# Attention phase: bf16 rounding constants, first-batch context rounding moved to VectorE, and first shared-weight split moved into the phase tail

A Trainium2 kernel in raw Bass, reviewed for correctness before it was run.

## The reference

~~~python
import numpy as np
import jax
import jax.numpy as jnp
def _softmax(x, axis=-1):
    return jax.nn.softmax(x, axis=axis)
def _gelu(x):
    return jax.nn.gelu(x, approximate=True)
def _silu(x):
    return jax.nn.silu(x)
def _sigmoid(x):
    return jax.nn.sigmoid(x)
def _layernorm(x, axis=-1, eps=1e-05):
    m = jnp.mean(x, axis=axis, keepdims=True)
    v = jnp.var(x, axis=axis, keepdims=True)
    return (x - m) / jnp.sqrt(v + eps)
def _scatter_add(tgt, idx, src, axis=0):
    return tgt.at[idx].add(src)
def _segment_sum(src, seg, n):
    return jax.ops.segment_sum(src, seg, n)
kernel_name = 'mk_xattn_ffn_d1_seqx_r2_4ff449'
def setup_inputs(seed: int=0):
    np.random.seed(seed)
    _w = jnp.asarray
    def _rec_inputs():
        import jax
        import jax.numpy as jnp
        _rk = jax.random.key(seed)
        x = -7.109e-05 + 0.9999 * jax.random.normal(jax.random.fold_in(_rk, 1), (4, 1024, 1024), jnp.float32)
        _lenS = 1024 - jax.random.randint(jax.random.fold_in(_rk, 7), (4,), 0, max(1, 1024 // 4) + 1, jnp.int32)
        _lenS2 = 1024 - jax.random.randint(jax.random.fold_in(_rk, 8), (4,), 0, max(1, 1024 // 4) + 1, jnp.int32)
        _ctx_2048P = jax.random.normal(jax.random.fold_in(_rk, 11), (4, 16, 1024), jnp.float32)
        _ctx_2048c = jax.random.dirichlet(jax.random.fold_in(_rk, 511), 0.3 * jnp.ones((16,), jnp.float32), (4, 1024))
        _ctx_2048t = jnp.einsum('bsk,bkd->bsd', _ctx_2048c, _ctx_2048P)
        _ctx_2048t = _ctx_2048t * jax.lax.rsqrt(jnp.mean(jnp.square(_ctx_2048t)) + 1e-12) * 0.953939
        ctx_2048 = -3.05549e-07 + 0.0199987 * (_ctx_2048t + 0.3 * jax.random.normal(jax.random.fold_in(_rk, 611), (4, 1024, 1024), jnp.float32))
        return (x, ctx_2048)
    x, ctx_2048 = _rec_inputs()
    def _L0_xattn_setup():
        import jax, jax.numpy as jnp
        import numpy as np
        FP8_MAX = 448.0
        ACT_EPS = 0.0001
        W_EPS = 1e-06
        BLK = 128
        def quant_dequant_act_1x128(x):
            E, M, K = x.shape
            xb = x.reshape(E, M, K // BLK, BLK)
            amax = jnp.max(jnp.abs(xb), axis=-1, keepdims=True)
            safe = jnp.maximum(amax, ACT_EPS)
            q = (xb * (FP8_MAX / safe)).astype(jnp.float8_e4m3fn)
            return (q.astype(jnp.float32) * (safe / FP8_MAX)).reshape(E, M, K)
        def quant_dequant_weight_128x128(w):
            E, N, K = w.shape
            wb = w.reshape(E, N // BLK, BLK, K // BLK, BLK)
            amax = jnp.max(jnp.abs(wb), axis=(2, 4), keepdims=True)
            safe = jnp.maximum(amax, W_EPS)
            q = (wb * (FP8_MAX / safe)).astype(jnp.float8_e4m3fn)
            return (q.astype(jnp.float32) * (safe / FP8_MAX)).reshape(E, N, K)
        key = jax.random.key(seed)
        kx, kw = jax.random.split(key)
        E, M, K, N = (8, 2048, 1024, 1024)
        x = jax.random.normal(kx, (E, M, K), dtype=jnp.float32)
        weight = jax.random.normal(kw, (E, N, K), dtype=jnp.float32) * 0.02
        return {'x': x, 'weight': weight}
    _L0_xattn_all = _L0_xattn_setup()
    _L0_xattn_in = {k: v for k, v in _L0_xattn_all.items() if k in ()}
    del _L0_xattn_all
    def _L0_ffn_setup():
        import jax, jax.numpy as jnp
        import numpy as np
        B, S, H = (2, 1024, 1024)
        E, G, TKG, K = (32, 8, 4, 8)
        I, SI = (512, 1024)
        ROUTED_SCALE = 2.5
        def _moe_forward(hidden_states, router_w, router_bias, w_gate, w_up, w_down, sw_gate, sw_up, sw_down):
            x = hidden_states.reshape(-1, H)
            T = x.shape[0]
            logits = x.astype(jnp.float32) @ router_w.astype(jnp.float32)
            scores = jax.nn.sigmoid(logits)
            scores_grouped = (scores + router_bias).reshape(T, G, E // G)
            top2, _ = jax.lax.top_k(scores_grouped, 2)
            group_scores = top2.sum(-1)
            _, top_groups = jax.lax.top_k(group_scores, TKG)
            mask = jnp.ones((T, G), bool).at[jnp.arange(T)[:, None], top_groups].set(False)
            masked = jnp.where(mask[:, :, None], 0.0, scores_grouped).reshape(T, E)
            _, top_k_index = jax.lax.top_k(masked, K)
            tkw = jnp.take_along_axis(scores, top_k_index, axis=-1)
            tkw = tkw / tkw.sum(-1, keepdims=True)
            tkw = (tkw * ROUTED_SCALE).astype(hidden_states.dtype)
            flat_idx = top_k_index.reshape(-1)
            sort_idx = jnp.argsort(flat_idx)
            xs = jnp.repeat(x, K, axis=0)[sort_idx]
            group_sizes = jnp.bincount(flat_idx, length=E).astype(jnp.int32)
            gate = jax.lax.ragged_dot(xs, w_gate, group_sizes)
            up = jax.lax.ragged_dot(xs, w_up, group_sizes)
            down = jax.lax.ragged_dot(jax.nn.silu(gate) * up, w_down, group_sizes)
            unsort = jnp.argsort(sort_idx)
            routed = (down[unsort].reshape(T, K, H) * tkw[..., None]).sum(axis=1)
            shared = jax.nn.silu(x @ sw_gate) * (x @ sw_up) @ sw_down
            return (routed + shared).reshape(hidden_states.shape)
        key = jax.random.key(seed)
        ks = jax.random.split(key, 9)
        def w(k, shape, fan_in):
            return jax.random.normal(k, shape, jnp.float32) / np.float32(np.sqrt(fan_in))
        return dict(hidden_states=jax.random.normal(ks[0], (B, S, H), jnp.float32), router_w=w(ks[1], (H, E), H), router_bias=jnp.zeros((E,), jnp.float32), w_gate=w(ks[2], (E, H, I), H), w_up=w(ks[3], (E, H, I), H), w_down=w(ks[4], (E, I, H), I), sw_gate=w(ks[5], (H, SI), H), sw_up=w(ks[6], (H, SI), H), sw_down=w(ks[7], (SI, H), SI))
    _L0_ffn_all = _L0_ffn_setup()
    _L0_ffn_in = {k: v for k, v in _L0_ffn_all.items() if k in ('router_w', 'router_bias', 'w_gate', 'w_up', 'w_down', 'sw_gate', 'sw_up', 'sw_down')}
    del _L0_ffn_all
    return {'x': x, 'ctx_2048': ctx_2048, 'L0_ffn_router_w': _L0_ffn_in['router_w'], 'L0_ffn_router_bias': _L0_ffn_in['router_bias'], 'L0_ffn_w_gate': _L0_ffn_in['w_gate'], 'L0_ffn_w_up': _L0_ffn_in['w_up'], 'L0_ffn_w_down': _L0_ffn_in['w_down'], 'L0_ffn_sw_gate': _L0_ffn_in['sw_gate'], 'L0_ffn_sw_up': _L0_ffn_in['sw_up'], 'L0_ffn_sw_down': _L0_ffn_in['sw_down']}
def reference(x, ctx_2048, L0_ffn_router_w, L0_ffn_router_bias, L0_ffn_w_gate, L0_ffn_w_up, L0_ffn_w_down, L0_ffn_sw_gate, L0_ffn_sw_up, L0_ffn_sw_down):
    import jax
    import jax.numpy as jnp
    def _L0_xattn_ref(x, weight):
        import jax, jax.numpy as jnp
        import numpy as np
        FP8_MAX = 448.0
        ACT_EPS = 0.0001
        W_EPS = 1e-06
        BLK = 128
        def quant_dequant_act_1x128(x):
            E, M, K = x.shape
            xb = x.reshape(E, M, K // BLK, BLK)
            amax = jnp.max(jnp.abs(xb), axis=-1, keepdims=True)
            safe = jnp.maximum(amax, ACT_EPS)
            q = (xb * (FP8_MAX / safe)).astype(jnp.float8_e4m3fn)
            return (q.astype(jnp.float32) * (safe / FP8_MAX)).reshape(E, M, K)
        def quant_dequant_weight_128x128(w):
            E, N, K = w.shape
            wb = w.reshape(E, N // BLK, BLK, K // BLK, BLK)
            amax = jnp.max(jnp.abs(wb), axis=(2, 4), keepdims=True)
            safe = jnp.maximum(amax, W_EPS)
            q = (wb * (FP8_MAX / safe)).astype(jnp.float8_e4m3fn)
            return (q.astype(jnp.float32) * (safe / FP8_MAX)).reshape(E, N, K)
        xq = quant_dequant_act_1x128(x)
        wq = quant_dequant_weight_128x128(weight)
        return jnp.einsum('emk,enk->emn', xq, wq)
    def _L0_ffn_ref(hidden_states, router_w, router_bias, w_gate, w_up, w_down, sw_gate, sw_up, sw_down):
        import jax, jax.numpy as jnp
        import numpy as np
        B, S, H = (2, 1024, 1024)
        E, G, TKG, K = (32, 8, 4, 8)
        I, SI = (512, 1024)
        ROUTED_SCALE = 2.5
        def _moe_forward(hidden_states, router_w, router_bias, w_gate, w_up, w_down, sw_gate, sw_up, sw_down):
            x = hidden_states.reshape(-1, H)
            T = x.shape[0]
            logits = x.astype(jnp.float32) @ router_w.astype(jnp.float32)
            scores = jax.nn.sigmoid(logits)
            scores_grouped = (scores + router_bias).reshape(T, G, E // G)
            top2, _ = jax.lax.top_k(scores_grouped, 2)
            group_scores = top2.sum(-1)
            _, top_groups = jax.lax.top_k(group_scores, TKG)
            mask = jnp.ones((T, G), bool).at[jnp.arange(T)[:, None], top_groups].set(False)
            masked = jnp.where(mask[:, :, None], 0.0, scores_grouped).reshape(T, E)
            _, top_k_index = jax.lax.top_k(masked, K)
            tkw = jnp.take_along_axis(scores, top_k_index, axis=-1)
            tkw = tkw / tkw.sum(-1, keepdims=True)
            tkw = (tkw * ROUTED_SCALE).astype(hidden_states.dtype)
            flat_idx = top_k_index.reshape(-1)
            sort_idx = jnp.argsort(flat_idx)
            xs = jnp.repeat(x, K, axis=0)[sort_idx]
            group_sizes = jnp.bincount(flat_idx, length=E).astype(jnp.int32)
            gate = jax.lax.ragged_dot(xs, w_gate, group_sizes)
            up = jax.lax.ragged_dot(xs, w_up, group_sizes)
            down = jax.lax.ragged_dot(jax.nn.silu(gate) * up, w_down, group_sizes)
            unsort = jnp.argsort(sort_idx)
            routed = (down[unsort].reshape(T, K, H) * tkw[..., None]).sum(axis=1)
            shared = jax.nn.silu(x @ sw_gate) * (x @ sw_up) @ sw_down
            return (routed + shared).reshape(hidden_states.shape)
        return _moe_forward(hidden_states, router_w, router_bias, w_gate, w_up, w_down, sw_gate, sw_up, sw_down)
    x = x + _L0_xattn_ref(_layernorm(x, axis=-1), ctx_2048)
    x = x + _L0_ffn_ref(_layernorm(x, axis=-1), L0_ffn_router_w, L0_ffn_router_bias, L0_ffn_w_gate, L0_ffn_w_up, L0_ffn_w_down, L0_ffn_sw_gate, L0_ffn_sw_up, L0_ffn_sw_down)
    return x
_drawn_inputs = setup_inputs
def setup_inputs(seed=0):
    import zlib
    import numpy as np
    out = dict(_drawn_inputs(seed))
    spreads = {'L0_ffn_router_bias': (0.0, 0.1)}
    factors = {}
    for name, (base, spread) in spreads.items():
        noise = np.random.default_rng([zlib.crc32(name.encode()), seed]).standard_normal(out[name].shape)
        drawn = base * np.exp(spread * noise) if base else spread * noise
        out[name] = jnp.asarray(drawn.astype(out[name].dtype))
    for name, factor in factors.items():
        out[name] = (out[name] * factor).astype(out[name].dtype)
    return out
~~~

## The kernel before

This version passed the check below.

Parts that the change does not touch are left out, as marked.

~~~python
import concourse.bass as bass
from concourse import mybir
from contextlib import ExitStack
F32 = mybir.dt.float32
F32R = mybir.dt.float32r
BF16 = mybir.dt.bfloat16
I32 = mybir.dt.int32
U32 = mybir.dt.uint32
ALU = mybir.AluOpType
ACT = mybir.ActivationFunctionType
AX_X = mybir.AxisListType.X
RMAX = bass.bass_isa.ReduceOp.max
P = 128
B, S, H = 4, 1024, 1024
T = B * S
TT = T // P
BT = S // P
KB = H // P
E, G, TOPG, TOPK = 32, 8, 4, 8
EG = E // G
I = 512
IB = I // P
SH = 2
LN_EPS, ACT_EPS, W_EPS, FP8_MAX = 1e-5, 1e-4, 1e-6, 448.0
ROUTED_SCALE = 2.5
SHT = SH * TT
RT = (T * TOPK + (P - 1) * E) // P + 1
NT = SHT + RT
LT = NT + 3
NE = SH + E
CH = KB * I
PARTS = 4
CP = CH // PARTS
MT = 3 * P
MAGIC = 1.5 * 2.0 ** 23
LOG2E, LN2_HI, LN2_LO = 1.4426950408889634, 0.693145751953125, 1.42860677e-06
EXP_C = [1.0, 1 / 2, 1 / 6, 1 / 24, 1 / 120, 1 / 720, 1 / 5040]
TAKEN = -3.0e38
ROUTE_STEPS = 20
COUNT_TILE = 14
COUNT_PAIR = COUNT_TILE // 2
assert NT % 2 == 0 and NT <= MT - 1 and IB * H == CH
def xattn_moe_program(nc, x, ctx_in, router_w, router_b, w_gate, w_up, w_down, sw_gate, sw_up, sw_down, out):
    x_rows = x.rearrange("b s h -> (b s) h")
    ctx_rows = ctx_in.rearrange("b s h -> (b s) h")
    tokens = nc.dram_tensor("tokens", [T + P, H], F32, kind="Internal").ap()
    slots = nc.dram_tensor("slots", [P * LT, 2], I32, kind="Internal").ap()
    tile_sets = nc.dram_tensor("tile_sets", [2, MT], I32, kind="Internal").ap()
    with ExitStack() as stack:
        def sb(name, shape, dt=F32):
            return stack.enter_context(nc.sbuf_tensor(name, shape, dt))
        def sem(name):
            return stack.enter_context(nc.semaphore(name))
# ... lines 54 to 98 left out
        bank = [stack.enter_context(nc.psum_tensor(f"bank{n}", [P, 512], F32)) for n in range(8)]
# ... lines 100 to 168 left out
        s_y = sem("s_y")
        block = stack.enter_context(nc.Block())
        v3 = lambda ap, a, b: ap.rearrange("p (a b) -> p a b", a=a, b=b)
        ctxT_hi = w_hi.rearrange("p c n -> p (c n)")[:, CH:CH + KB * S].rearrange("p (k n) -> p k n", k=KB)
        ctxT_lo = w_lo.rearrange("p c n -> p (c n)")[:, CH:CH + KB * S].rearrange("p (k n) -> p k n", k=KB)
        wide = lambda n: scr[:, n, :]
        NP = TT * TOPK
        slot_f = scr[:, 4, 0:NP].rearrange("p (i k) -> p i k", k=TOPK)
        slot_rows = scr[:, 4, NP:2 * NP].bitcast(I32)
        picks = scr[:, 4, 2 * NP:4 * NP].bitcast(I32).rearrange("p (n two) -> p n two", two=2)
        slot_i = scr[:, 0, 0:2 * NP].bitcast(I32).rearrange("p (a n) -> p a n", a=2)
        raw_rows = w_raw.rearrange("p c n -> p (c n)").rearrange("p (r n) -> p r n", n=H)
        cin = raw_rows[:, 0:4, :].rearrange("p r n -> p (r n)")
        xin = raw_rows[:, 4:8, :].rearrange("p r n -> p (r n)")
        quot = [raw_rows[:, 8 + n, :] for n in range(2)]
        step = raw_rows[:, 10, :]
        cstep = raw_rows[:, 11, :]
        cq = sel_e
        qT = scr[:, 3:7, :].rearrange("p r n -> p (r n)").bitcast(BF16)
        def ring(buf, t):
            at = ((t.q * 2 + t.off % 4) % 4) * H
            return buf[:, bass.ds(at, H)]
        class At:
            def __init__(self, b, q, off):
                self.bv, self.bo = b
                self.q, self.off = q, off
                self.n = off % 2
            def lag(self, n):
                return At((self.bv, self.bo), self.q, self.off - n)
            def next_batch(self):
                return At((self.bv, self.bo + 1), self.q, self.off)
            def real(self):
                return not isinstance(self.bv, int) or 0 <= self.bo * BT + self.off < TT
            def count(self, per=1, more=0):
                return self.bv * (BT * per) + self.q * (2 * per) + ((self.bo * BT + self.off) * per + more)
            def half(self, per, more=0):
                return self.bv * (BT // 2 * per) + self.q * per + ((self.bo * (BT // 2) + self.off // 2) * per + more)
            def batch(self, per, more=0):
                return self.bv * per + ((self.bo + self.off // BT) * per + more)
            def within(self, per):
                return self.q * (2 * per) + (self.off % BT) * per
        def after(eng, s, n):
            if not isinstance(n, int) or n > 0:
                eng.wait_ge(s, n)
        def phase_a(eng, step_of):
            def batch(b):
                for j in range(4):
                    step_of(At(b, 0, j))
                with eng.Fori(0, 2) as q:
                    step_of(At(b, q, 4))
                    step_of(At(b, q, 5))
            batch((0, -1))
            batch((0, 0))
            with eng.Fori(0, B - 2) as b:
                batch((b, 1))
            batch((0, B - 1))
            for j in range(4):
                step_of(At((0, B), 0, j))
        @block.sync
        def _(sp):
            sp.dma_start(rw[:], router_w.rearrange("(k p) e -> p k e", p=P)).then_inc(s_rw, 16)
            sp.dma_start(bias[:], router_b.partition_broadcast(P)).then_inc(s_rw, 16)
            def loads(t):
                c = t.next_batch()
                if c.real():
                    after(sp, s_cround, c.count(1, -3))
                    sp.sem_inc(s_passed)
                    after(sp, s_cin[c.n], c.half(16))
                    sp.sem_inc(s_passed)
                    sp.dma_start(ring(cin, c), ctx_rows[bass.ds(c.count(P), P), :]).then_inc(s_cin[c.n], 16)
                if t.real():
                    after(sp, s_x1, t.count(1, -3))
                    sp.sem_inc(s_passed)
                    after(sp, s_xin[t.n], t.half(16))
                    sp.sem_inc(s_passed)
                    sp.dma_start(ring(xin, t), x_rows[bass.ds(t.count(P), P), :]).then_inc(s_xin[t.n], 16)
            phase_a(sp, loads)
            def chunk(c, s):
                return w_raw[:, c, :].rearrange("p (k n) -> p k n", n=s)
            for s in range(SH):
                for c, src in enumerate((sw_gate, sw_up, sw_down)):
                    if s == 0:
                        sp.wait_ge(*((s_cround, TT), (s_x1, TT), (s_qT, 2 * TT))[c])
                    else:
                        sp.wait_ge(s_wlo, PARTS * (3 * (s - 1) + c + 1))
                    if c < 2:
                        sp.dma_start(chunk(c, I), src[:, s * I:(s + 1) * I].rearrange("(k p) n -> p k n", p=P)).then_inc(s_raw[c], 16)
                    else:
                        sp.dma_start(chunk(c, H), src[s * I:(s + 1) * I, :].rearrange("(k p) n -> p k n", p=P)).then_inc(s_raw[c], 16)
            with sp.Fori(0, E) as e:
                for c, src in enumerate((w_gate, w_up, w_down)):
                    sp.wait_ge(s_wlo, e * (3 * PARTS) + PARTS * (3 * (SH - 1) + c + 1))
                    rows = src.rearrange("e k n -> (e k) n")[bass.ds(e * src.shape[1], src.shape[1]), :]
                    sp.dma_start(chunk(c, src.shape[2]), rows.rearrange("(k p) n -> p k n", p=P)).then_inc(s_raw[c], 16)
        @block.gpsimd
        def _(pool):
# ... lines 265 to 286 left out
            pool.affine_select(out=tri[:], in_=tri[:], compare_op=ALU.is_gt, fill=0.0,
                               base=0, pattern=[[1, P]], channel_multiplier=-1).then_inc(s_const, 1)
            pool.dma_start(slots.rearrange("(p t) two -> p (t two)", p=P), scr[:, 1, 0:2 * LT].bitcast(I32)).then_inc(s_init, 16)
            pool.dma_start(tokens[T:T + P, :], wide(0)).then_inc(s_init, 16)
            pool.dma_start(out[T:T + P, :], wide(0)).then_inc(s_init, 16)
            pool.wait_ge(s_init, 48)
            def pool_step(t):
                c = t.next_batch()
                if c.real():
                    pool.wait_ge(s_amax, c.count(1, 1))
                    after(pool, s_cinv, c.count(1, -1))
                    pool.sem_inc(s_passed)
                    pool.partition_all_reduce(amax_all[c.n][:], amax_c[:], P, RMAX).then_inc(s_amax_all, 1)
                c = c.lag(1)
                if c.real():
                    row = ring(cin, c)
                    pool.wait_ge(s_cstep, c.count(1, 1))
                    pool.sem_inc(s_passed)
                    pool.tensor_tensor(row, row, cstep, ALU.add).then_inc(s_csum, 1)
                    pool.wait_ge(s_csum, c.count(1, 1))
                    after(pool, s_cT, c.count(1))
                    pool.sem_inc(s_passed)
                    pool.tensor_tensor(cq[:], row, cstep, ALU.subtract).then_inc(s_cround, 1)
                z = t.lag(3)
                if z.real():
                    pool.wait_ge(s_norm, z.count(1, 1))
                    pool.sem_inc(s_passed)
                    pool.dma_start(tokens[bass.ds(z.count(P), P), :], wide(1)).then_inc(s_norm_st, 16)
                if t.real():
                    pool.wait_ge(s_scaled, t.count(1, 1))
                    pool.tensor_tensor(quot[t.n], quot[t.n], step, ALU.add).then_inc(s_zq, 1)
                    pool.wait_ge(s_zq, t.count(1, 1))
                    pool.tensor_tensor(quot[t.n], quot[t.n], step, ALU.subtract).then_inc(s_round, 1)
                z = t.lag(2)
                if z.real():
                    pool.wait_ge(s_x1, z.count(1, 1))
                    pool.sem_inc(s_passed)
                    pool.dma_start(out[bass.ds(z.count(P), P), :], row_out_t[z.n]).then_inc(s_x1_st[z.n], 16)
            phase_a(pool, pool_step)
            slot_tiles = slots.rearrange("(p t) two -> p t two", p=P)
            def load_idx(dst, t, done):
                pool.dma_start(dst[:], slot_tiles[:, bass.ds(t, 1), :].rearrange("p t two -> p (t two)")).then_inc(done, 16)
            def gather(n):
                pool.indirect_dma_start(out=row_in_t[n], out_offset=None, in_=tokens[:, :],
                                        in_offset=bass.IndirectOffsetOnAxis(ap=idx_g[n][:, 0:1].bitcast(U32), axis=0)).then_inc(s_gath[n], 16)
            def tile_step(it, n):
                pool.wait_ge(s_idx_g[n], it * 16 + 32)
                pool.wait_ge(s_xT, it * 4 + (2 * n + 2))
                pool.sem_inc(s_passed)
                gather(n)
                pool.wait_ge(s_gath[1 - n], it * 16 + (16 + 16 * n))
# ... lines 338 to 348 left out
                pool.indirect_dma_start(out=out[:, :], out_offset=bass.IndirectOffsetOnAxis(ap=idx_s[n][:, 0:1].bitcast(U32), axis=0),
                                        in_=row_out_t[n], in_offset=None, compute_op=ALU.add).then_inc(s_add[n], 16)
                pool.wait_ge(s_add[n], it * 16 + 16)
                pool.sem_inc(s_passed)
# ... lines 353 to 375 left out
            with pool.Fori(0, TT // 2) as i:
                for h in range(2):
                    after(pool, s_slot_st, i * (32 * TOPK) + h * (16 * TOPK))
                    pool.tensor_copy(stage_rows[:], slot_rows[:, bass.ds(i * (2 * TOPK) + h * TOPK, TOPK)]).then_inc(s_stage, 1)
                    pool.tensor_copy(stage_picks[:], picks.rearrange("p n two -> p (n two)")[:, bass.ds(i * (4 * TOPK) + h * (2 * TOPK), 2 * TOPK)]).then_inc(s_stage, 1)
                    pool.wait_ge(s_stage, i * 4 + (2 * h + 2))
                    pool.sem_inc(s_passed)
                    for k in range(TOPK):
                        pool.indirect_dma_start(out=slots[:, :], out_offset=bass.IndirectOffsetOnAxis(ap=stage_rows[:, k:k + 1].bitcast(U32), axis=0),
                                                in_=stage_picks[:, 2 * k:2 * k + 2], in_offset=None).then_inc(s_slot_st, 16)
                    tile_step(i + first, h)
            with pool.Fori(first + TT // 2, SHT // 2 - 2) as it:
                for n in range(2):
                    tile_step(it, n)
            pool.wait_ge(s_slot_st, 16 * TOPK * TT)
            pairs = pool.value_load(pairs_i[0:1, 0:1], min_val=SHT // 2 + 1, max_val=NT // 2)
            with pool.Fori(SHT // 2 - 2, NT // 2) as it:
                with pool.If(it < pairs):
                    for n in range(2):
                        tile_step(it, n)
            for s, more in ((s_add[0], 0), (s_add[1], 0), (s_idx_g[0], 32), (s_idx_g[1], 16), (s_idx_s[0], 16), (s_idx_s[1], 16), (s_gath[0], 16), (s_gath[1], 16)):
                pool.wait_ge(s, pairs * 16 + more)
                pool.sem_inc(s_passed)
        @block.scalar
        def _(act):
            def root(k, t):
                act.wait_ge(s_var[k], t.count(1, 1))
                act.activation(sd[k][:], sm[k][:, 0:1], ACT.Sqrt).then_inc(s_sqrt[k], 1)
            def context_hi(t, h):
                after(act, s_prod, t.batch(2 * BT, h - 1))
                after(act, s_cqT, t.batch(BT, BT // 2 * (h + 1)))
                for k in range(KB):
                    for i in range(4 * h, 4 * h + 4):
                        ins = act.activation(ctxT_hi[:, k, i * P:(i + 1) * P], qT[:, (i * KB + k) * P:(i * KB + k + 1) * P],
                                             ACT.Copy, scale=cscale[:, i * KB + k:i * KB + k + 1])
                    ins.then_inc(s_chi, 1)
            def context_quotient(c):
                if c.real():
                    act.wait_ge(s_cinv, c.count(1, 1))
                    for k in range(KB):
                        part = ring(cin, c)[:, k * P:(k + 1) * P]
                        ins = act.activation(part, part, ACT.Copy, scale=cinv[:, 1, k:k + 1])
                    ins.then_inc(s_cquot, 1)
            def act_step(t):
                c = t.next_batch()
                if t.real():
                    root(0, t)
                z = t.lag(3)
                if z.real():
                    act.wait_ge(s_root, z.count(1, 1))
                    after(act, s_norm_st, z.count(16))
                    after(act, s_nT, z.count(2))
                    act.activation(wide(1), row_out_t[z.n], ACT.Identity, bias=sm[1][:, 5:6], scale=sm[1][:, 4:5]).then_inc(s_norm, 1)
                if c.off != 0:
                    context_quotient(c)
                z = t.lag(1)
                if z.real():
                    after(act, s_prod, z.count(2))
                    for h in range(2):
                        act.wait_ge(s_qT, z.count(2, h + 1))
                        act.activation(xT_hi[:, 4 * h:4 * h + 4, :], v3(bank[h][:], 4, P), ACT.Copy).then_inc(s_qhi, 1)
                z = t.lag(4)
                if z.real():
                    act.wait_ge(s_logit, z.count(1, 1))
                    act.activation(wide(0)[:, bass.ds(z.count(E), E)], bank[4][:, 0:E], ACT.Copy).then_inc(s_logit_s, 1)
                z = t.lag(3)
                if z.real():
                    after(act, s_logit, z.count(1))
                    for h in range(2):
                        act.wait_ge(s_nT, z.count(2, h + 1))
                        act.activation(wide(2)[:, h * 512:(h + 1) * 512], bank[2 + h][:], ACT.Copy).then_inc(s_nTs, 1)
                z = c.lag(2)
                if z.real():
                    act.wait_ge(s_cT, z.count(1, 1))
                    after(act, s_clo, z.batch(2 * KB))
                    act.activation(qT[:, bass.ds(z.within(H), H)], bank[5][:].bitcast(BF16), ACT.Copy).then_inc(s_cqT, 1)
                if t.real() and t.off == 1:
                    context_hi(t, 1)
                z = t.lag(2)
                if z.real():
                    root(1, z)
                if t.real():
                    act.wait_ge(s_round, t.count(1, 1))
                    for k in range(KB):
                        ins = act.activation(quot[t.n][:, k * P:(k + 1) * P], quot[t.n][:, k * P:(k + 1) * P], ACT.Copy, scale=qscale[t.n][:, 2, k:k + 1])
                    ins.then_inc(s_back, 1)
                if t.real() and t.off == 0:
                    context_hi(t, 0)
                if c.off == 0:
                    context_quotient(c)
            phase_a(act, act_step)
            def split_hi(c, loaded):
                act.wait_ge(s_raw[c], loaded)
                for s in range(PARTS):
                    part = slice(s * CP, (s + 1) * CP)
                    act.activation(w_hi[:, c, part], w_raw[:, c, part], ACT.Copy).then_inc(s_whi, 1)
            def gathered_hi(k):
                for c in range(2):
                    act.wait_ge(s_xT, k * 2 + (c + 1))
                    act.activation(xT_hi[:, 4 * c:4 * c + 4, :], v3(bank[c][:], 4, P), ACT.Copy).then_inc(s_xhi, 1)
            split_hi(0, 16)
            act.wait_ge(s_prod, 2 * TT)
            for c in (1, 2):
                split_hi(c, 16)
            gathered_hi(0)
            def tile(it, n):
                t = it * 2 + n
                last = act.value_load(tile_row[0:1, 1, bass.ds(t, 1)], min_val=0, max_val=1)
                set_no = act.value_load(tile_row[0:1, 0, bass.ds(t, 1)], min_val=0, max_val=NE - 1)
                act.wait_ge(s_gate, t + 1)
                act.wait_ge(s_h, t * 2)
                act.activation(silu[:], bank[2][:], ACT.Silu).then_inc(s_silu, 1)
                with act.If(last > 0):
                    split_hi(0, set_no * 16 + 32)
                for u in range(2):
                    act.wait_ge(s_hT, t * 2 + (u + 1))
                    act.activation(hT_hi[:, 2 * u:2 * u + 2, :], v3(bank[5][:, 0:256], 2, P), ACT.Copy).then_inc(s_hhi, 1)
                act.wait_ge(s_up, t * 2 + 2)
                gathered_hi(t + 1)
                with act.If(last > 0):
                    split_hi(1, set_no * 16 + 32)
                    act.wait_ge(s_down, t * 2 + 2)
                    split_hi(2, set_no * 16 + 32)
                for c in range(2):
                    act.wait_ge(s_down, t * 2 + (c + 1))
# ... lines 501 to 518 left out
        def _(v):
            chain = [None, 0, 0]
            def start(s, before):
                chain[:] = [s, before, 0]
            def link(ins):
                chain[2] += 1
                ins.then_inc(chain[0], 1)
                v.wait_ge(chain[0], chain[1] + chain[2])
            def moments(src, k):
                v.bn_stats(stats[k][:, 0, :], src[:, 0:512])
                link(v.bn_stats(stats[k][:, 1, :], src[:, 512:1024]))
                v.sem_inc(s_passed)
                link(v.bn_aggr(mv[k][:], stats[k].rearrange("p a b -> p (a b)")))
                v.tensor_scalar(sm[k][:, 0:1], mv[k][:, 1:2], LN_EPS, None, ALU.add).then_inc(s_var[k], 1)
            def inverse_root(k):
                m = sm[k]
                link(v.reciprocal(m[:, 1:2], sd[k][:]))
                link(v.scalar_tensor_tensor(m[:, 2:3], m[:, 1:2], m[:, 0:1], m[:, 1:2], ALU.mult, ALU.mult))
                link(v.tensor_scalar(m[:, 3:4], m[:, 2:3], -0.5, 1.5, ALU.mult, ALU.add))
                link(v.tensor_tensor(m[:, 4:5], m[:, 3:4], m[:, 1:2], ALU.mult))
            def rounding_step(dst, src):
                link(v.tensor_scalar(dst.bitcast(U32), src.bitcast(U32), 0x7F800000, None, ALU.bitwise_and))
                return v.tensor_scalar(dst, dst, 2.0 ** -6, 1.5 * 2.0 ** 20, ALU.max, ALU.mult)
            K_CS, K_C, K_Q, K_P, K_R = 1, 2, 13, 2, 4
            def context_lo(t, h):
                for k in range(KB):
                    v.wait_ge(s_chi, t.batch(2 * KB, KB * h + k + 1))
                    for i in range(4 * h, 4 * h + 4):
                        ins = v.scalar_tensor_tensor(ctxT_lo[:, k, i * P:(i + 1) * P], qT[:, (i * KB + k) * P:(i * KB + k + 1) * P],
                                                     cscale[:, i * KB + k:i * KB + k + 1], ctxT_hi[:, k, i * P:(i + 1) * P].bitcast(F32),
                                                     ALU.mult, ALU.subtract)
                    ins.then_inc(s_clo, 1)
            def context_scales(c):
                if c.real():
                    start(s_dve_ctx, c.count(K_C))
                    v.wait_ge(s_amax_all, c.count(1, 1))
                    link(v.tensor_scalar(cinv[:, 0, :], amax_all[c.n][:], W_EPS, None, ALU.max))
                    link(v.reciprocal(cinv[:, 1, :], cinv[:, 0, :]))
                    v.tensor_scalar(cscale[:, bass.ds(c.within(KB), KB)], cinv[:, 0, :], 1.0 / FP8_MAX, None, ALU.mult)
                    v.tensor_scalar(cinv[:, 1, :], cinv[:, 1, :], FP8_MAX, None, ALU.mult).then_inc(s_cinv, 1)
                    assert chain[2] == K_C, chain
            def dve_step(t):
                c = t.next_batch()
                if c.real():
                    v.wait_ge(s_cin[c.n], c.half(16, 16))
                    after(v, s_amax_all, c.count(1))
                    v.tensor_reduce(amax_c[:], v3(ring(cin, c), KB, P), AX_X, ALU.max, apply_absolute_value=True).then_inc(s_amax, 1)
                z = c.lag(1)
                if z.real():
                    start(s_dve_cs, z.count(K_CS))
                    v.wait_ge(s_cquot, z.count(1, 1))
                    after(v, s_cround, z.count(1))
                    rounding_step(cstep, ring(cin, z)).then_inc(s_cstep, 1)
                    assert chain[2] == K_CS, chain
                if t.real():
                    start(s_dve_q, t.count(K_Q))
                    v.wait_ge(s_xin[t.n], t.half(16, 16))
                    moments(ring(xin, t), 0)
                    mine = list(chain)
                if c.off != 0:
                    context_scales(c)
                z = t.lag(3)
                if z.real():
                    start(s_dve_r, z.count(K_R))
                    v.wait_ge(s_sqrt[1], z.count(1, 1))
                    after(v, s_norm, z.count(1))
                    inverse_root(1)
                    v.scalar_tensor_tensor(sm[1][:, 5:6], mv[1][:, 0:1], -1.0, sm[1][:, 4:5], ALU.mult, ALU.mult).then_inc(s_root, 1)
                    assert chain[2] == K_R, chain
                if t.real():
# ... lines 589 to 591 left out
                    inverse_root(0)
                    after(v, s_qT, t.count(2, -2))
                    link(v.tensor_scalar(q, ring(xin, t), mv[0][:, 0:1], sm[0][:, 4:5], ALU.subtract, ALU.mult))
                    link(v.tensor_reduce(amax[:], v3(q, KB, P), AX_X, ALU.max, apply_absolute_value=True))
                    link(v.tensor_scalar(qs[:, 0, :], amax[:], ACT_EPS, None, ALU.max))
                    link(v.reciprocal(qs[:, 1, :], qs[:, 0, :]))
                    v.tensor_scalar(qs[:, 1, :], qs[:, 1, :], FP8_MAX, None, ALU.mult)
                    link(v.tensor_scalar(qs[:, 2, :], qs[:, 0, :], 1.0 / FP8_MAX, None, ALU.mult))
                    link(v.tensor_tensor(v3(q, KB, P), v3(q, KB, P), qs[:, 1, :].unsqueeze(2).to_broadcast([P, KB, P]), ALU.mult))
                    after(v, s_round, t.count(1))
                    rounding_step(step, q).then_inc(s_scaled, 1)
                    assert chain[2] == K_Q, chain
                z = t.lag(2)
                if z.real():
                    after(v, s_x1_st[z.n], z.half(16))
                    after(v, s_norm, z.count(1, -1))
                    for h in range(2):
                        cols = slice(h * 512, (h + 1) * 512)
                        v.wait_ge(s_prod, z.count(2, h + 1))
                        ins = v.tensor_tensor(row_out_t[z.n][:, cols], bank[6 + h][:], ring(xin, z)[:, cols], ALU.add)
                    ins.then_inc(s_x1, 1)
                y = t.lag(1)
                if y.real():
                    for h in range(2):
                        v.wait_ge(s_qhi, y.count(2, h + 1))
                        v.tensor_tensor(xT_lo[:, 4 * h:4 * h + 4, :], v3(bank[h][:], 4, P),
                                        xT_hi[:, 4 * h:4 * h + 4, :].bitcast(F32), ALU.subtract).then_inc(s_qlo, 1)
                if t.real() and t.off == 1:
                    context_lo(t, 1)
                if z.real():
                    start(s_dve_p, z.count(K_P))
                    v.wait_ge(s_x1, z.count(1, 1))
                    after(v, s_root, z.count(1))
                    moments(row_out_t[z.n], 1)
                    assert chain[2] == K_P, chain
                if t.real() and t.off == 0:
                    context_lo(t, 0)
                if c.off == 0:
                    context_scales(c)
            v.wait_ge(s_const, 18)
            phase_a(v, dve_step)
            def split_lo(c, parts, before):
                for s in parts:
                    part = slice(s * CP, (s + 1) * CP)
                    v.wait_ge(s_whi, before + (c * PARTS + s + 1))
                    v.tensor_tensor(w_lo[:, c, part], w_raw[:, c, part], w_hi[:, c, part].bitcast(F32), ALU.subtract).then_inc(s_wlo, 1)
            def gathered_lo(k):
                for c in range(2):
                    v.wait_ge(s_xhi, k * 2 + (c + 1))
                    v.tensor_tensor(xT_lo[:, 4 * c:4 * c + 4, :], v3(bank[c][:], 4, P),
                                    xT_hi[:, 4 * c:4 * c + 4, :].bitcast(F32), ALU.subtract).then_inc(s_xlo, 1)
            def tile(it, n):
                t = it * 2 + n
                early = isinstance(t, int)
                if not early:
                    last = v.value_load(tile_row[0:1, 1, bass.ds(t, 1)], min_val=0, max_val=1)
                    set_no = v.value_load(tile_row[0:1, 0, bass.ds(t, 1)], min_val=0, max_val=NE - 1)
                    with v.If(last > 0):
                        split_lo(0, range(0, PARTS // 2), set_no * (3 * PARTS) + 3 * PARTS)
                v.wait_ge(s_silu, t + 1)
                for u in range(2):
                    cols = slice(256 * u, 256 * u + 256)
                    v.wait_ge(s_up, t * 2 + (u + 1))
                    v.tensor_tensor(hid[:, cols], bank[3 + u][:, 0:256], silu[:, cols], ALU.mult).then_inc(s_h, 1)
                    v.wait_ge(s_hhi, t * 2 + (u + 1))
                    v.tensor_tensor(hT_lo[:, 2 * u:2 * u + 2, :], v3(bank[5][:, 0:256], 2, P),
                                    hT_hi[:, 2 * u:2 * u + 2, :].bitcast(F32), ALU.subtract).then_inc(s_hlo, 1)
                gathered_lo(t + 1)
                if not early:
                    with v.If(last > 0):
                        split_lo(0, range(PARTS // 2, PARTS), set_no * (3 * PARTS) + 3 * PARTS)
                        for c in (1, 2):
                            split_lo(c, range(PARTS), set_no * (3 * PARTS) + 3 * PARTS)
# ... lines 665 to 763 left out
            def numbered(ks):
                place = eti(0).rearrange("p e i -> p i e")
                picks_w = picks.bitcast(F32).rearrange("p (i k) two -> p i k two", k=TOPK)
                for k in ks:
                    link(v.scalar_tensor_tensor(tte(3), tte(2), float(k + 1), place, ALU.is_equal, ALU.mult))
# ... lines 769 to 771 left out
            def tables():
                tok = token_no[:].unsqueeze(2).to_broadcast([P, TT, TOPK])
                v.tensor_copy(picks.rearrange("p (i k) two -> p i k two", k=TOPK)[:, :, :, 0], tok)
                link(v.tensor_copy(slot_i[:, 0, :], slot_f.rearrange("p i k -> p (i k)")))
                link(v.tensor_scalar(slot_i[:, 1, :], slot_i[:, 0, :], 7, None, ALU.logical_shift_right))
                link(v.tensor_scalar(slot_i[:, 0, :], slot_i[:, 0, :], P - 1, None, ALU.bitwise_and))
                v.scalar_tensor_tensor(slot_rows[:], slot_i[:, 0, :], float(LT), slot_i[:, 1, :], ALU.mult, ALU.add).then_inc(s_slots, 1)
                v.tensor_copy(tile_f[:, 0, :], tile_no[:])
                link(v.tensor_scalar(tile_f[:, 1, :], tile_no[:], 1.0, None, ALU.add))
                cmp = lambda d: wide(2 + d)[:, 0:3 * E].rearrange("p (c e) -> p c e", e=E)
                ends = ef[:, 7, :].unsqueeze(1).to_broadcast([P, 3, E])
                for d in range(2):
                    link(v.tensor_tensor(cmp(d), tile_f[:, d, :].unsqueeze(2).to_broadcast([P, 3, E]), ends, ALU.is_ge))
                    link(v.tensor_reduce(tile_c[:, d, :], cmp(d), AX_X, ALU.add))
                    link(v.scalar_tensor_tensor(tile_c[:, d, :], tile_f[:, d, :], float(TT), tile_c[:, d, :], ALU.is_ge, ALU.add))
                    link(v.scalar_tensor_tensor(tile_c[:, d, :], tile_f[:, d, :], float(SHT), tile_c[:, d, :], ALU.is_ge, ALU.add))
                    link(v.tensor_scalar(tile_c[:, d, :], tile_c[:, d, :], float(NE - 1), None, ALU.min))
                v.tensor_copy(set_i[:, 0, :], tile_c[:, 0, :])
                v.tensor_tensor(set_i[:, 1, :], tile_c[:, 1, :], tile_c[:, 0, :], ALU.subtract).then_inc(s_sets, 1)
            split_lo(0, range(PARTS), 0)
            gathered_lo(0)
            scores_1()
            for c in (1, 2):
                split_lo(c, range(PARTS), 0)
            groups = TT // 8
            tile(0, 0)
            scores_2()
            tile(0, 1)
            scores_3()
            tile(0, 2)
            groups_1()
            tile(0, 3)
            groups_2()
            tile(0, 4)
            groups_3()
# ... lines 807 to 832 left out
        def _(pe):
            def transposes(dst, src, c, done):
                for k in range(4):
                    last = pe.transpose(dst[:, k * P:(k + 1) * P], src[:, (4 * c + k) * P:(4 * c + k + 1) * P], ident[:])
                last.then_inc(done, 1)
            def products(dst, xs, ws, first, last):
                pe.matmul(dst, xs[0], ws[0], start=first, stop=False)
                pe.matmul(dst, xs[0], ws[1], start=False, stop=False)
# ... lines 841 to 843 left out
            def pe_step(t):
# ... lines 845 to 866 left out
                for h in range(2):
# ... lines 868 to 875 left out
                    if h == 0 and c.real():
                        pe.wait_ge(s_cround, c.count(1, 1))
                        after(pe, s_cqT, c.count(1))
                        for k in range(KB):
                            last = pe.transpose(bank[5][:].bitcast(BF16)[:, k * P:(k + 1) * P], cq[:, k * P:(k + 1) * P], ident_b[:])
                        last.then_inc(s_cT, 1)
            phase_a(pe, pe_step)
            def count_picks():
# ... lines 884 to 896 left out
            def tile(it, n):
                t = it * 2 + n
                set_no = pe.value_load(tile_row[0:1, 0, bass.ds(t, 1)], min_val=0, max_val=NE - 1)
                pe.wait_ge(s_xlo, t * 2 + 2)
                pe.wait_ge(s_wlo, set_no * (3 * PARTS) + 1 * PARTS)
                hi, lo = w_of(0, I)
                for k in range(KB):
                    last = products(bank[2][:], (xT_hi[:, k, :], xT_lo[:, k, :]), (hi[:, k, :], lo[:, k, :]), k == 0, k == KB - 1)
                last.then_inc(s_gate, 1)
                pe.wait_ge(s_wlo, set_no * (3 * PARTS) + 2 * PARTS)
                hi, lo = w_of(1, I)
                def hidden(u):
# ... lines 909 to 922 left out
                hidden(1)
                pe.wait_ge(s_wlo, set_no * (3 * PARTS) + 3 * PARTS)
                pe.wait_ge(s_y, t * 2)
                hi, lo = w_of(2, H)
# ... lines 927 to 950 left out
_INS = ['x', 'ctx_2048', 'L0_ffn_router_w', 'L0_ffn_router_bias', 'L0_ffn_w_gate', 'L0_ffn_w_up', 'L0_ffn_w_down',
        'L0_ffn_sw_gate', 'L0_ffn_sw_up', 'L0_ffn_sw_down']
def kernel(**inputs):
# ... lines 954 to 959 left out
    for name in _INS:
        a = _np.ascontiguousarray(inputs[name])
        arrays[f"in_{name}_dram"] = a
        args.append(nc.dram_tensor(f"in_{name}_dram", a.shape, _mybir.dt.from_np(a.dtype), kind="ExternalInput").ap())
    args.append(nc.dram_tensor("out_0_dram", (T + P, H), F32, kind="ExternalOutput").ap())
# ... lines 965 to 968 left out
~~~

## The change

The change shortens phase A and the hand-over to the MoE tiles. The per-element rounding constants `step` and `cstep` are always 1.5 times a power of two, so they are kept in bf16 and built from the upper halves of the fp32 words. In the first context batch, where VectorE has no token work, the final subtraction of the rounding moves from GpSimd to VectorE. The hi/lo split of the first shared gate weight is spread one part per step over the four drain steps of phase A.

~~~diff
--- before.py
+++ after.py
@@ -5,8 +5,9 @@
 F32R = mybir.dt.float32r
 BF16 = mybir.dt.bfloat16
 I32 = mybir.dt.int32
 U32 = mybir.dt.uint32
+U16 = mybir.dt.uint16
 ALU = mybir.AluOpType
 ACT = mybir.ActivationFunctionType
 AX_X = mybir.AxisListType.X
 RMAX = bass.bass_isa.ReduceOp.max
@@ -180,10 +181,10 @@
         raw_rows = w_raw.rearrange("p c n -> p (c n)").rearrange("p (r n) -> p r n", n=H)
         cin = raw_rows[:, 0:4, :].rearrange("p r n -> p (r n)")
         xin = raw_rows[:, 4:8, :].rearrange("p r n -> p (r n)")
         quot = [raw_rows[:, 8 + n, :] for n in range(2)]
-        step = raw_rows[:, 10, :]
-        cstep = raw_rows[:, 11, :]
+        step = raw_rows[:, 10, 0:H // 2].bitcast(BF16)
+        cstep = raw_rows[:, 11, 0:H // 2].bitcast(BF16)
         cq = sel_e
         qT = scr[:, 3:7, :].rearrange("p r n -> p (r n)").bitcast(BF16)
         def ring(buf, t):
             at = ((t.q * 2 + t.off % 4) % 4) * H
@@ -209,8 +210,10 @@
                 return self.q * (2 * per) + (self.off % BT) * per
         def after(eng, s, n):
             if not isinstance(n, int) or n > 0:
                 eng.wait_ge(s, n)
+        def first_batch(c):
+            return isinstance(c.bv, int) and c.bo * BT + c.off < BT
         def phase_a(eng, step_of):
             def batch(b):
                 for j in range(4):
                     step_of(At(b, 0, j))
@@ -302,12 +305,13 @@
                     row = ring(cin, c)
                     pool.wait_ge(s_cstep, c.count(1, 1))
                     pool.sem_inc(s_passed)
                     pool.tensor_tensor(row, row, cstep, ALU.add).then_inc(s_csum, 1)
-                    pool.wait_ge(s_csum, c.count(1, 1))
-                    after(pool, s_cT, c.count(1))
-                    pool.sem_inc(s_passed)
-                    pool.tensor_tensor(cq[:], row, cstep, ALU.subtract).then_inc(s_cround, 1)
+                    if not first_batch(c):
+                        pool.wait_ge(s_csum, c.count(1, 1))
+                        after(pool, s_cT, c.count(1))
+                        pool.sem_inc(s_passed)
+                        pool.tensor_tensor(cq[:], row, cstep, ALU.subtract).then_inc(s_cround, 1)
                 z = t.lag(3)
                 if z.real():
                     pool.wait_ge(s_norm, z.count(1, 1))
                     pool.sem_inc(s_passed)
@@ -400,8 +404,13 @@
         def _(act):
             def root(k, t):
                 act.wait_ge(s_var[k], t.count(1, 1))
                 act.activation(sd[k][:], sm[k][:, 0:1], ACT.Sqrt).then_inc(s_sqrt[k], 1)
+            def split_hi(c, loaded, parts=range(PARTS)):
+                act.wait_ge(s_raw[c], loaded)
+                for s in parts:
+                    part = slice(s * CP, (s + 1) * CP)
+                    act.activation(w_hi[:, c, part], w_raw[:, c, part], ACT.Copy).then_inc(s_whi, 1)
             def context_hi(t, h):
                 after(act, s_prod, t.batch(2 * BT, h - 1))
                 after(act, s_cqT, t.batch(BT, BT // 2 * (h + 1)))
                 for k in range(KB):
@@ -462,19 +471,15 @@
                 if t.real() and t.off == 0:
                     context_hi(t, 0)
                 if c.off == 0:
                     context_quotient(c)
+                if isinstance(t.bv, int) and t.bo == B:
+                    split_hi(0, 16, [t.off])
             phase_a(act, act_step)
-            def split_hi(c, loaded):
-                act.wait_ge(s_raw[c], loaded)
-                for s in range(PARTS):
-                    part = slice(s * CP, (s + 1) * CP)
-                    act.activation(w_hi[:, c, part], w_raw[:, c, part], ACT.Copy).then_inc(s_whi, 1)
             def gathered_hi(k):
                 for c in range(2):
                     act.wait_ge(s_xT, k * 2 + (c + 1))
                     act.activation(xT_hi[:, 4 * c:4 * c + 4, :], v3(bank[c][:], 4, P), ACT.Copy).then_inc(s_xhi, 1)
-            split_hi(0, 16)
             act.wait_ge(s_prod, 2 * TT)
             for c in (1, 2):
                 split_hi(c, 16)
             gathered_hi(0)
@@ -536,11 +541,17 @@
                 link(v.scalar_tensor_tensor(m[:, 2:3], m[:, 1:2], m[:, 0:1], m[:, 1:2], ALU.mult, ALU.mult))
                 link(v.tensor_scalar(m[:, 3:4], m[:, 2:3], -0.5, 1.5, ALU.mult, ALU.add))
                 link(v.tensor_tensor(m[:, 4:5], m[:, 3:4], m[:, 1:2], ALU.mult))
             def rounding_step(dst, src):
-                link(v.tensor_scalar(dst.bitcast(U32), src.bitcast(U32), 0x7F800000, None, ALU.bitwise_and))
+                upper = src.bitcast(U16).rearrange("p (n two) -> p n two", two=2)[:, :, 1]
+                link(v.tensor_scalar(dst.bitcast(U16), upper, 0x7F80, None, ALU.bitwise_and))
                 return v.tensor_scalar(dst, dst, 2.0 ** -6, 1.5 * 2.0 ** 20, ALU.max, ALU.mult)
             K_CS, K_C, K_Q, K_P, K_R = 1, 2, 13, 2, 4
+            def split_lo(c, parts, before):
+                for s in parts:
+                    part = slice(s * CP, (s + 1) * CP)
+                    v.wait_ge(s_whi, before + (c * PARTS + s + 1))
+                    v.tensor_tensor(w_lo[:, c, part], w_raw[:, c, part], w_hi[:, c, part].bitcast(F32), ALU.subtract).then_inc(s_wlo, 1)
             def context_lo(t, h):
                 for k in range(KB):
                     v.wait_ge(s_chi, t.batch(2 * KB, KB * h + k + 1))
                     for i in range(4 * h, 4 * h + 4):
@@ -556,21 +567,30 @@
                     link(v.reciprocal(cinv[:, 1, :], cinv[:, 0, :]))
                     v.tensor_scalar(cscale[:, bass.ds(c.within(KB), KB)], cinv[:, 0, :], 1.0 / FP8_MAX, None, ALU.mult)
                     v.tensor_scalar(cinv[:, 1, :], cinv[:, 1, :], FP8_MAX, None, ALU.mult).then_inc(s_cinv, 1)
                     assert chain[2] == K_C, chain
+            def context_rounded(z):
+                v.wait_ge(s_csum, z.count(1, 1))
+                after(v, s_cT, z.count(1))
+                v.tensor_tensor(cq[:], ring(cin, z), cstep, ALU.subtract).then_inc(s_cround, 1)
             def dve_step(t):
                 c = t.next_batch()
                 if c.real():
                     v.wait_ge(s_cin[c.n], c.half(16, 16))
                     after(v, s_amax_all, c.count(1))
                     v.tensor_reduce(amax_c[:], v3(ring(cin, c), KB, P), AX_X, ALU.max, apply_absolute_value=True).then_inc(s_amax, 1)
+                z = c.lag(2)
+                if z.real() and first_batch(z) and z.off != -1:
+                    context_rounded(z)
                 z = c.lag(1)
                 if z.real():
                     start(s_dve_cs, z.count(K_CS))
                     v.wait_ge(s_cquot, z.count(1, 1))
                     after(v, s_cround, z.count(1))
                     rounding_step(cstep, ring(cin, z)).then_inc(s_cstep, 1)
                     assert chain[2] == K_CS, chain
+                    if first_batch(z) and z.off == -1:
+                        context_rounded(z)
                 if t.real():
                     start(s_dve_q, t.count(K_Q))
                     v.wait_ge(s_xin[t.n], t.half(16, 16))
                     moments(ring(xin, t), 0)
@@ -627,15 +647,12 @@
                 if t.real() and t.off == 0:
                     context_lo(t, 0)
                 if c.off == 0:
                     context_scales(c)
+                if isinstance(t.bv, int) and t.bo == B:
+                    split_lo(0, [t.off], 0)
             v.wait_ge(s_const, 18)
             phase_a(v, dve_step)
-            def split_lo(c, parts, before):
-                for s in parts:
-                    part = slice(s * CP, (s + 1) * CP)
-                    v.wait_ge(s_whi, before + (c * PARTS + s + 1))
-                    v.tensor_tensor(w_lo[:, c, part], w_raw[:, c, part], w_hi[:, c, part].bitcast(F32), ALU.subtract).then_inc(s_wlo, 1)
             def gathered_lo(k):
                 for c in range(2):
                     v.wait_ge(s_xhi, k * 2 + (c + 1))
                     v.tensor_tensor(xT_lo[:, 4 * c:4 * c + 4, :], v3(bank[c][:], 4, P),
@@ -787,9 +804,8 @@
                     link(v.scalar_tensor_tensor(tile_c[:, d, :], tile_f[:, d, :], float(SHT), tile_c[:, d, :], ALU.is_ge, ALU.add))
                     link(v.tensor_scalar(tile_c[:, d, :], tile_c[:, d, :], float(NE - 1), None, ALU.min))
                 v.tensor_copy(set_i[:, 0, :], tile_c[:, 0, :])
                 v.tensor_tensor(set_i[:, 1, :], tile_c[:, 1, :], tile_c[:, 0, :], ALU.subtract).then_inc(s_sets, 1)
-            split_lo(0, range(PARTS), 0)
             gathered_lo(0)
             scores_1()
             for c in (1, 2):
                 split_lo(c, range(PARTS), 0)
~~~

## The check

The check is the build for the chip, then a run in the instruction-level simulator with its race detector on. The run must end, and the outputs must be finite and agree with the reference within bounds. The ways it can end:

A. it passes
B. a data race: two accesses to the same memory (SBUF, PSUM or DRAM) that nothing orders, a PSUM bank conflict among them
C. a semaphore race: a wait that different increments can meet, or an increment or clear that is not ordered with a wait and can change what the wait sees
D. deadlock or hang: instructions wait on each other for ever, whether the build finds the cycle, the simulator stops, or the run times out
E. NaN or inf turns up in an output or on the way
F. wrong values: finite, but they differ from the reference by more than the check allows
G. a read of memory that was never written or still holds another tile's data, or an access out of bounds
H. the build refuses the kernel: no space, an operand or instruction that the hardware rules do not allow, or a check of the builder such as low-precision accumulation
I. the chip stops the program with an error

## The review, before the run

**Who increments `s_cround`.** It now has two producers: VectorE for context rows 0–7 and GpSimd for rows 8–31.
- `first_batch` tests `c.bo * BT + c.off < BT` with an integer `bv`. Row 7 appears in the next batch as `bo=1, off=-1`, giving 7, which is true. Row 8 is false, and register batches are false.
- VectorE covers rows 0–5 at lag 2 in the first batch. Row 6 (`off=-2`) comes at lag 2 in step 8. Row 7 (`off=-1`) comes at lag 1 in the same step, and step 9 skips it through `z.off != -1`. Every row is rounded once.
- Handover: GpSimd's row 8 waits for `s_cstep` 9. VectorE raises that only after `after(v, s_cround, z.count(1))` has seen 8, so the increments stay in one order.

**Buffers of the context path.**
- `cstep`: `context_rounded(k)` waits for `s_csum` k+1, which follows GpSimd's wait on `s_cstep`. This also orders VectorE's read after its own write. The next overwrite waits for `s_cround`.
- `cq`: each write waits for `s_cT`, so PE has read the previous row.
- `cin` ring of four: the load of row c waits for `s_cround` c-3. A row c-4 of the first batch is rounded by VectorE in step c-2 or earlier, before VectorE needs row c. `-2 % 4` and `-1 % 4` give slots 2 and 3, correct for rows 6 and 7.

**Deadlock at step 8.** VectorE reduces row 8, rounds row 6, builds `cstep` for row 7, then waits for `s_csum` 8.
- GpSimd step 8 needs `s_amax` 9, already issued, and `s_cinv` 7, then adds row 7.
- VectorE also needs `s_cT` 7. PE can transpose row 6 because `s_cround` is 7 and `s_cqT` needs only 6.
- The old GpSimd code waited for the same `s_cT` value before its token work, so the hidden PE order needs none of GpSimd's step 8 token work and likely tolerates this.

**Tail split.** `t.bo == B` holds only in the four closing steps with `off` 0–3, exactly `PARTS`.
- `s_whi` reaches 1–4 in order, and `split_lo(0, [t.off], 0)` waits for 1–4. `s_wlo` ends at 4 as before.
- `s_raw[0]` comes from a load whose own wait is only for `s_cround` = 32. The later load that needs `s_x1` = 32 is queued behind it and does not hold it.
- In ACT step 32 every wait before the split is met by VectorE work ahead of its own split in that step (`s_root`, `s_qlo` through PE, `s_var[1]`). No cycle forms.
- `ctxT_hi` and `ctxT_lo` start at `CH`, so chunk 0 of `w_hi` and `w_lo` is not a live context operand. The old kernel split it without waiting on `s_prod`. A hidden alias is the remaining doubt.
- The second load into `w_raw` chunk 0 still waits for `s_wlo` 4.

**Numerics.** Masking the upper half with 0x7F80 keeps the same sign-free exponent as 0x7F800000. After the maximum with 2^-6, multiplying by 1.5·2^20 gives a value with one fraction bit, exact in bf16. Add and subtract still compute in fp32. The Trainium skill (DVE scalar operands and raw-bit mode) says a uint16 stream is zero-extended and its low 16 bits written back, so the AND is exact. Chain counts stay at `K_CS` = 1 and `K_Q` = 13.

**Shapes and alignment.** `step` and `cstep` are 512 fp32 words seen as 1024 bf16. `upper` is [P, 1024] with stride 2, starting at an odd 16-bit element. The Trainium skill (SBUF, operand start alignment) allows a 2-byte dtype at any multiple of 2 bytes. Mixed fp32 and bf16 inputs are new for GpSimd's `tensor_tensor`; VectorE already mixes them in `context_lo`.

**Least trusted.** `src.bitcast(U16)` is applied to `ring(cin, z)` after a register `bass.ds` slice. The visible code narrows only static views before slicing, as `qT` does; the old bitcast on this view kept the size. If the register offset were not doubled, the mask would read the wrong row. An offset held in elements should scale with the view.

Chances: A 74%, B 5%, C 3%, D 4%, E 1%, F 4%, G 1%, H 7%, I 1%.

Forecast: A

## The result

The version passed the check.

## An earlier try

An earlier version of this change failed with a data race:

~~~text
RaceCondition: Single-core race (core 0)
READ(w_raw) without proper synchronization with prior op WRITE(w_raw) that updates s_cin1 to 96, but this READ only waited on s_cin1 >= 80. The prior op is SDMA packets on HWDGE queue of SP (qSPDynamicHW) engines 0,1,2,3,4,5,6,7,8,9,10,11,12,13,14,15 (#16 on engine 0).
Prior Instruction I-150 :  SP DMACopy out=[dt.float32@w_raw_set+3072:[[12288, 128], [1, 1024]]] in=[dt.float32@in_ctx_2048_dram_set+1441792:[[1024, 128], [1, 1024]]] queue=qSPDynamicHW mode=Copy oob_is_err=True cce_op=AluOpType.bypass single_packet=False ant_dge_precooked=True  update:S[s_cin1]+=16
Current Instruction I-3998 : DVE TensorTensor wait:S[s_cT]>=7 out=[dt.bfloat16@sel_e_set:[[1024, 128], [1, 1024]]] in=[dt.float32@w_raw_set+3072:[[12288, 128], [1, 1024]], dt.bfloat16@w_raw_set+22528:[[24576, 128], [1, 1024]]] op=AluOpType.subtract  update:S[s_cround]++1
~~~

From that version to this one:

~~~diff
--- before.py
+++ after.py
@@ -573,19 +573,19 @@
                 after(v, s_cT, z.count(1))
                 v.tensor_tensor(cq[:], ring(cin, z), cstep, ALU.subtract).then_inc(s_cround, 1)
             def dve_step(t):
                 c = t.next_batch()
                 if c.real():
                     v.wait_ge(s_cin[c.n], c.half(16, 16))
                     after(v, s_amax_all, c.count(1))
                     v.tensor_reduce(amax_c[:], v3(ring(cin, c), KB, P), AX_X, ALU.max, apply_absolute_value=True).then_inc(s_amax, 1)
                 z = c.lag(2)
-                if z.real() and first_batch(z):
+                if z.real() and first_batch(z) and z.off != -1:
                     context_rounded(z)
                 z = c.lag(1)
                 if z.real():
                     start(s_dve_cs, z.count(K_CS))
                     v.wait_ge(s_cquot, z.count(1, 1))
                     after(v, s_cround, z.count(1))
                     rounding_step(cstep, ring(cin, z)).then_inc(s_cstep, 1)
                     assert chain[2] == K_CS, chain
                     if first_batch(z) and z.off == -1:
~~~

## Which parts matter

Each of these was run through the same check:

- the change without its part at lines 404 to 471 (from `def context_hi(t, h):`) of the kernel before: deadlocked ("DeadlockException: Deadlock detected! / simulate(): machine quiescent with 6 timeline(s) still parked — deadlock: /   core 0 I-1236: parked on SemWait { wait: SyncWait { sync_type: semaphore, id: 134, ant_name: Some("s_norm"), wait_mode: sem_ge_imm, wait_value: Some(31), wait_reg: None }, receive_overhead_ns: 8 }")

## Why

**One rounding per context row.** `batch((0, -1))` makes eight steps (four straight, then two trips of two), so `batch((0, 0))` opens with step 8, where `c` is row 8. VectorE rounds row k at `c.lag(2)` for rows 0–6. Row 7 is rounded at `c.lag(1)` of step 8, where its offset is -1. In step 9, `c.lag(2)` is row 7 again, and `z.off != -1` skips it. Row 8 fails `first_batch`, so GpSimd takes over.

The earlier try lacked that one condition, and its tool text matches this count.
- The racing read is at `w_raw_set+3072`, ring slot 3, with `s_cT` >= 7: row 7 a second time.
- The source offset 1441792 is 1408 · 1024, which is row 11, also slot 3.
- SP loads row 11 once `s_cround` reaches 8, which the first rounding of row 7 allows.
- In step 9 VectorE has waited only for row 9, `c.half(16, 16)` = 80, while row 11 brings `s_cin1` to 96.

The duplicate's own waits, `s_csum` 8 and `s_cT` 7, were already met, so nothing held it back. It would also have raised `s_cround` once too often; what that would have done is not run.

**Two producers of `s_cround`.** GpSimd's row 8 waits for `s_cstep` 9. VectorE raises that only after `after(v, s_cround, z.count(1))` has seen 8. The order of increments is therefore fixed at the handover. `cstep` is rewritten only after the same wait, and `cq` only after `s_cT`.

**The wait inside step 8.** VectorE raises `s_cstep` 8 and then waits for `s_csum` 8. GpSimd reaches its add of row 7 after `s_amax` 9, issued at the head of VectorE's step, and `s_cinv` 7, raised in step 6. No token work stands between.

**The split in the closing steps.** VectorE's half cannot move without ACT's, and the run with a part left out shows it. In that run ACT has no split inside `phase_a(act, act_step)`, while VectorE's `split_lo(0, [t.off], 0)` already stands in the tail. The old call `split_hi(0, 16)` lies below line 471, outside the left-out part, so by the line numbers it is removed there too, and ACT's first `s_whi` would come from the loop `for c in (1, 2):` after phase A. Steps are numbered here by the row of `t`, so step 32 is the first closing step.
- VectorE ends step 32 on `s_whi` >= 1.
- ACT gets through step 32: `s_root` 30 and `s_var[1]` 31 are raised in VectorE's step 32 ahead of its split.
- In step 33 ACT waits for `s_root` 31 (row 30 at lag 3). VectorE raises that only in its step 33, behind the split.
- ACT's first increment of `s_whi` comes after `phase_a` in that run, so each waits for the other. `s_norm` never reaches 31, the value in the printed message.

The message does not name the parked engine. GpSimd's step 33 asks for exactly 31, but lines left out may ask for it too. In the full version ACT splits part 0 at the end of step 32, and the loop is open.

**Memory of the split.** Chunk 0 of `w_raw` is the `cin` ring, and SP refills it after `s_cround` reaches `TT`. `ctxT_hi` and `ctxT_lo` start at `CH`, so chunk 0 of `w_hi` and `w_lo` holds no context. Chunks 1 and 2 still wait for `s_prod` 2·`TT`.

**Numerics.** The upper 16 bits masked with 0x7F80 keep the whole exponent. The product, 1.5 times a power of two, has one fraction bit and is exact in bf16. Moving the constants from fp32 to bf16 thus loses nothing.

**Not settled.** No run leaves out the bf16 part alone. That `src.bitcast(U16)` scales the register offset of `ring` is supported only by the whole check passing. Whether row 7 could have stayed at lag 2 in step 9, with the call in step 8 dropped, is not run.

## On a chip

No chip run is shown, so whether moving the subtraction and the split saves time is open. The odd 16-bit start of `upper` rests on a skill page, which reports exact VectorE reads of SBUF at 2 bytes past a 4-byte boundary on trn2. For GpSimd's `tensor_tensor` with one fp32 and one bf16 input, nothing shown gives a chip measurement.

## The review in hindsight

The forecast was right. The deciding step for the rounding was the count by row: "Row 7 (`off=-1`) comes at lag 1 in the same step, and step 9 skips it through `z.off != -1`." That is exactly the condition whose absence gave the earlier try its race.

The tail argument was also the right one: "every wait before the split is met by VectorE work ahead of its own split in that step". The run that left ACT's half out deadlocked, which is what that ordering predicts once no ACT split stands ahead of its later waits on VectorE.

One real gap remains. The place named as least trusted was closed with "An offset held in elements should scale with the view", a supposition and no line of code. The passing result supports it, but the review did not establish it. For the step 8 deadlock, the PE lines left out were covered by comparison with the wait GpSimd made before, which held GpSimd's token work and not VectorE's.

## What to carry to other kernels

When a stage of a software pipeline moves to another engine and runs at two different lags around a boundary, list every row against the step that handles it, and look for a row handled twice or never. A repeated row waits on counts that its first pass already saw reached, so those waits do not hold it off a buffer that the next load may already be writing. When a producer and consumer pair moves into the steps of a loop, do not move the consumer's half alone, and check that each step's waits are met by work ahead of the new wait on the other engine.
